# A change to a kernel

A Trainium2 kernel in Tile. Each change is traced through the code before it is run; then its result is given, and at the end why.

## The kernel

This version passes the check below. Parts that the changes do not touch are left out, as marked.

~~~python
from contextlib import ExitStack
import concourse.bass as bass
import concourse.tile as tile
from concourse import mybir
from concourse.masks import make_identity
from concourse._compat import with_exitstack
F32 = mybir.dt.float32
AF = mybir.ActivationFunctionType
OP = mybir.AluOpType
AX = mybir.AxisListType
PSUM = bass.MemoryType.PSUM
P = 128
# ... lines 13 to 34 left out
):
    nc = tc.nc
    B, N, F = x.shape
    C = N // P
    H, _, D = w_heads.shape
    G = min(8, B)
    NG = B // G
    F2 = 2 * F
    Q = P // 32
    const = ctx.enter_context(tc.tile_pool(name="const", bufs=1))
    xpool = ctx.enter_context(tc.tile_pool(name="xpool", bufs=1))
    tiny = ctx.enter_context(tc.tile_pool(name="tiny", bufs=4))
    ident = const.tile([P, P], F32, name="ident")
# ... lines 48 to 52 left out
    early = ctx.enter_context(tc.tile_pool(name="early", bufs=1))
# ... lines 54 to 57 left out
    xs = [xpool.tile([P, G, C, F], F32, name=f"x{g}") for g in range(NG)]
# ... lines 59 to 85 left out
    b_out2 = const.tile([P, 1], F32, name="b_out2")
    wh_sb = const.tile([P, H, D], F32, name="wh_sb")
# ... lines 88 to 94 left out
    for g in range(1, NG):
        load_x(g, 0, G)
    wo_sb = const.tile([P, H, F], F32, name="wo_sb")
    nc.sync.dma_start(wo_sb, w_out.rearrange("(h d) f -> d h f", d=D))
    bh_raw = setup.tile([H, D], F32, name="bh_raw")
    nc.gpsimd.dma_start(bh_raw, b_heads)
    wgv = setup.tile([P, F + 1], F32, name="wgv")
    bh = const.tile([P, H], F32, name="bh")
    m2 = const.tile([P, H, F], F32, name="m2")
    bh01 = const.tile([P, H], F32, name="bh01")
    wa1 = setup.tile([P, P], F32, name="wa1")
    adj_t_ctx = ExitStack()
    adj_t_pool = adj_t_ctx.enter_context(tc.tile_pool(name="adjt", bufs=1))
# ... lines 108 to 110 left out
    BC = B * C
# ... lines 112 to 114 left out
    least_out = const.tile([P, B // 2], F32, name="least_out")
# ... lines 116 to 120 left out
    def scales():
        own = tiny.tile([P, C], F32, name="own_edge")
        for c in range(C):
            d = row_pair("d")[:, 0, :P]
            nc.vector.scalar_tensor_tensor(
                d, adj_p[:, c, c], 1.0, ident, op0=OP.mult, op1=OP.mult,
# ... lines 127 to 134 left out
        nc.vector.tensor_tensor(root_d, root_d, root, OP.add)
        nc.vector.tensor_scalar(root_d, root_d, 0.5, None, op0=OP.mult)
        ones = row_pair("ones")[:, 0, :P]
        nc.vector.memset(ones, 1.0)
        ps = acc("urow_ps", [P, N])
        for c in range(C):
            d = row_pair("d")[:, 0, :P]
            nc.vector.tensor_scalar(d, ident, root_d[:, c : c + 1], None, op0=OP.mult)
# ... lines 143 to 145 left out
        nc.scalar.copy(urow, ps)
    def judge_rows(c):
        both, t = row_pair("edge"), row_pair("t")[:, 0]
# ... lines 149 to 161 left out
        nc.vector.tensor_reduce(
            sound[:, 2 + C + c : 3 + C + c], both.rearrange("p k n -> p (k n)"), AX.X, OP.min
        )
    def halves(k):
        return slice(k * F, (k + 1) * F)
    def row_pair(name):
        return pairs_of[0].tile([P, 2, N], F32, name=name, tag="row")
    acc_of, pairs_of = [], []
    def acc(name, shape):
        return acc_of[0].tile(shape, F32, name=name, tag=acc_of[1])
    def judge():
        own = tiny.tile([P, 1], F32, name="own")
        nc.vector.tensor_reduce(own, sound, AX.X, OP.min)
        ps = acc("own_ps", [1, P])
        nc.tensor.transpose(ps, own, ident)
        nc.vector.tensor_reduce(unsound, ps, AX.X, OP.min)
        nc.vector.tensor_scalar(unsound, unsound, 0.0, None, op0=OP.is_equal)
    def order_adj():
        for c in range(C):
            (nc.vector.tensor_copy if c % 2 == 0 else nc.scalar.copy)(
                adj_p[:, c], adj_raw[:, c].rearrange("p (q k) -> p k q", k=C)
            )
    def transpose_adj(ps):
        for k in range(C):
            pt = ps.tile([P, N], F32, name="pt", tag="ps")
            for c in range(C):
                nc.tensor.transpose(pt[:, c * P : (c + 1) * P], adj_p[:, c, k, :], ident)
            nc.scalar.copy(adj_t[:, k, :], pt)
    def gat_weights():
        pw = acc("wgT_ps", [P, F2])
        nc.tensor.transpose(pw, wg2, ident)
        for k in range(2):
            nc.scalar.copy(wgv[halves(k), :F], pw[halves(k), halves(k)])
        pa = acc("wa_ps", [P, 2])
        nc.tensor.matmul(pa, lhsT=wg2, rhs=a12, start=True, stop=True)
        wa = setup.tile([P, 2], F32, name="wa")
        nc.scalar.copy(wa, pa)
# ... lines 199 to 202 left out
        pz = acc("size_ps", [P, 2])
# ... lines 204 to 208 left out
    def flow_weights():
        whT = pairs_of[0].tile([P, H, 2, F], F32, name="whT", tag="row")
        pt = acc("whT_ps", [P, H, F])
        for h in range(H):
            nc.tensor.transpose(pt[:, h], wh_sb[:F, h, :], ident[:F, :F])
        for k in range(2):
            nc.scalar.copy(whT[:, :, k], pt)
        pm = acc("m2_ps", [P, H, F])
        for h in range(H):
# ... lines 218 to 223 left out
            )
        nc.scalar.copy(m2, pm)
        pb = acc("bh_ps", [P, H])
        nc.tensor.transpose(pb, bh_raw, ident[:H, :H])
        nc.scalar.copy(bh, pb)
        nc.scalar.mul(bh01, pb, 0.01)
        nc.vector.tensor_reduce(
            least[:, BC : BC + 1], m2.rearrange("p h f -> p (h f)"), AX.X, OP.min,
            apply_absolute_value=True,
        )
    def pair_transpose(ps_pool, sb_tile, h, tag, evac, ps_tag="ps"):
        pt = ps_pool.tile([P, N], F32, name=f"{tag}_ps", tag=ps_tag)
        for c in range(C):
            nc.tensor.transpose(pt[:, c * P : (c + 1) * P], h[:, c], ident)
# ... lines 238 to 251 stand in the diff
    ones = const.tile([P, 32], F32, name="ones32")
    nc.gpsimd.memset(ones, 1.0)
    class Pair:
        def begin(self):
# ... lines 256 to 276 stand in the diff
            ps = ps_s.tile([P, 2, N], F32, name="s_ps")
            self.s_ps[r] = ps
            for k in range(2):
                nc.tensor.matmul(
                    ps[:, k], lhsT=g[halves(k), r * P : (r + 1) * P], rhs=x[halves(k), :],
                    start=True, stop=True,
                )
        def maxima(self, r):
            if r == 0:
                self.begin()
            ps = self.s_ps.pop(r)
            self.p[r] = pbuf.tile([P, 2, N], F32, name="p_att")
            for k in range(2):
                at = k * C + r
                nc.vector.tensor_tensor_reduce(
                    out=self.p[r][:, k], in0=ps[:, k], in1=flow_neg[:, r], scale=-1.0,
                    scalar=BIG, op0=OP.add, op1=OP.min, accum_out=self.top[:, at : at + 1],
                )
        def spread_out(self):
            t = tiny.tile([P, 32], F32, name="top_t")
            nc.vector.transpose(t, self.top)
            self.top_row = dram.tile([2 * C, P], F32, name="top_row")
            for q in range(Q):
                nc.sync.dma_start(
                    self.top_row[:, q * 32 : (q + 1) * 32], t[q * 32 : q * 32 + 2 * C, :]
                )
        def spread_in(self):
            self.topb = wk.tile([P, 2, N], F32, name="topb")
            nc.sync.dma_start(
                self.topb.rearrange("p k n -> p (k n)"),
                self.top_row.rearrange("(o r) p -> o (r p)", o=1).to_broadcast([P, 2 * N]),
            )
        def shift(self, r):
            nc.gpsimd.tensor_tensor(self.p[r], self.p[r], self.topb, OP.subtract)
        def exps(self, r):
            nc.scalar.activation(self.p[r], self.p[r], AF.Exp, scale=-1.0)
        def values(self, j):
            if j == 0:
                self.av = ps_v.tile([P, N], F32, name="av")
            for k in range(2):
                nc.tensor.matmul(
                    self.av[halves(k), :], lhsT=self.v(k, j), rhs=self.p[j][:, k],
                    start=(j == 0), stop=(j == C - 1),
                )
        def totals(self):
            ps = ps_m.tile([P, N], F32, name="tot_ps", tag="m")
            for j in range(C):
                for k in range(2):
                    q = (2 * k + j % 2) * 32
                    nc.tensor.matmul(
                        ps[q : q + 32, :], lhsT=ones, rhs=self.p[j][:, k],
                        start=(j < 2), stop=(j >= 2),
                    )
            self.tot = wk.tile([P, N], F32, name="tot", bufs=1)
            nc.scalar.copy(self.tot, ps)
        def totals_out(self):
            self.tot_row = dram.tile([Q, N], F32, name="tot_row")
            for q in range(Q):
                nc.sync.dma_start(self.tot_row[q : q + 1, :], self.tot[q * 32 : q * 32 + 1, :])
        def totals_in(self):
            self.parts = tiny.tile([P, 2, 2, C], F32, name="parts")
            nc.sync.dma_start(
                self.parts.rearrange("p k h r -> p (k h) r"),
                self.tot_row.rearrange("q (p r) -> p q r", r=C),
            )
        def recips(self):
            rec = tiny.tile([P, 2, C], F32, name="rec_flow")
            nc.vector.tensor_reduce(
                rec, self.parts.rearrange("p k h r -> p k r h"), AX.X, OP.add
            )
            nc.vector.reciprocal(rec, rec)
            self.rec_row = dram.tile([2, N], F32, name="rec_row")
            nc.sync.dma_start(self.rec_row.rearrange("k (p r) -> p k r", r=C), rec)
        def recips_in(self):
            self.recb = wk.tile([P, N], F32, name="recb", bufs=1)
            for k in range(2):
                nc.sync.dma_start(
                    self.recb[halves(k), :], self.rec_row[k : k + 1].to_broadcast([F, N])
                )
# ... lines 356 to 367 stand in the diff
        hx = {}
        cat = {}
# ... lines 370 to 381 stand in the diff
                for c in range(C):
                    nc.scalar.activation(
# ... lines 384 to 391 stand in the diff
                h = Heads.hn[b]
                hs = Heads.hs[b] = early.tile([P, C, 2, F], F32, name="hs3", bufs=2)
                for c in range(C):
                    nc.scalar.mul(
                        hs[:, c], h[:, c, None].to_broadcast([P, 2, F]), root_d[:, c : c + 1]
                    )
# ... lines 398 to 481 stand in the diff
                nc.tensor.transpose(ps[:, c], self.gT[:, c * P : (c + 1) * P], ident)
# ... lines 483 to 525 stand in the diff
            n = src.shape[0]
            nc.tensor.transpose(ps[:rows, :n], src, ident[:n, :n])
            return ps[:rows, :n]
        own = tiny.tile([P, 1], F32, name="own")
        nc.vector.tensor_reduce(own, least, AX.X, OP.min)
        two = tiny.tile([1, 2], F32, name="two")
        nc.vector.tensor_reduce(two[:, 0:1], across(own, 1, "own_ps"), AX.X, OP.min)
        best = tiny.tile([B // 2, 2], F32, name="best")
        nc.vector.tensor_reduce(
            best,
            across(least_out, B // 2, "out_ps").rearrange("b (k f) -> b k f", k=2),
            AX.X, OP.max,
        )
        worst = tiny.tile([B // 2, 1], F32, name="worst")
        nc.vector.tensor_reduce(worst, best, AX.X, OP.min)
        nc.vector.tensor_reduce(
            two[:, 1:2], across(worst, 1, "worst_ps"), AX.X, OP.min
        )
        flag = tiny.tile([1, 1], F32, name="flag")
        nc.vector.tensor_reduce(flag, two, AX.X, OP.min)
        nc.vector.scalar_tensor_tensor(
# ... lines 547 to 629 stand in the diff
        tc.tile_pool(name="ln_a", bufs=3) as lnp,
        tc.tile_pool(name="h_a", bufs=6) as hap,
        tc.tile_pool(name="work_a", bufs=2) as work,
        tc.tile_pool(name="ps_a", bufs=4, space=PSUM) as ps_t,
        tc.tile_pool(name="ps_o", bufs=2, space=PSUM) as ps_o,
        tc.tile_pool(name="ps_g", bufs=2, space=PSUM) as ps_g,
    ):
        M = B // 2
        def pair_of(i):
            b = 2 * i
            return xs[b // G][:, b % G : b % G + 2]
        def centre(to, i):
            x4 = pair_of(i)
            mean = tiny.tile([P, 2, C], F32, name="mean", bufs=B // 2 + 12)
            nc.vector.tensor_reduce(mean, x4, AX.X, OP.add)
# ... lines 645 to 649 left out
        class Norm:
            def __init__(self, i):
                self.i = i
            def a(self):
                self.h = hap.tile([P, C, 2, F], F32, name="hn")
# ... lines 655 to 666 left out
        class Spread:
# ... lines 668 to 670 left out
            def add(self, n):
                nc.vector.tensor_reduce(self.var[:, len(self.norms)], n.sq, AX.X, OP.add)
                self.norms.append(n)
            def root(self):
                self.m = len(self.norms)
                if self.m:
                    self.std = tiny.tile([P, 4, 2, C], F32, name="std")
                    nc.scalar.activation(
                        self.std[:, : self.m], self.var[:, : self.m], AF.Sqrt,
                        bias=eps, scale=1.0 / F,
                    )
            def turn(self):
                if self.m:
                    rstd = tiny.tile([P, 4, 2, C], F32, name="rstd", bufs=B // 2 + 9)
# ... lines 685 to 694 left out
        def copied(p, tag):
            t = work.tile([P, N], F32, name=tag)
            nc.scalar.copy(t, p)
            return t
        def flipped(h, tag):
            return pair_transpose(
                ps_t, lambda n: work.tile([P, N], F32, name=n), h, tag, nc.scalar.copy
# ... lines 702 to 714 left out
        class Gat:
# ... lines 716 to 719 left out
            def prepare(self):
# ... lines 721 to 723 left out
                for b in range(2 * C):
                    for k in range(2):
                        nc.tensor.matmul(
                            self.wh_ps[b // C][halves(k), b % C],
                            lhsT=self.ht[halves(k), b * F : (b + 1) * F],
                            rhs=wgv[halves(k), :], start=True, stop=True,
                        )
                e1 = ps_t.tile([P, N], F32, name="e1_ps", tag="ps")
                for k in range(2):
                    nc.tensor.matmul(
                        e1[halves(k), :], lhsT=wa1[halves(k), :F], rhs=self.ht[halves(k), :],
# ... lines 735 to 738 left out
                for b in range(2):
                    e2 = self.wh_ps[b][:, :, F]
                    some = slice(b * C, (b + 1) * C)
                    nc.scalar.activation(self.v[:, some, F], e2, AF.Exp, scale=0.2)
                    nc.scalar.activation(self.q[:, some], e2, AF.Exp, scale=0.8)
                self.c = row_pair("c")[:, 0]
                nc.scalar.activation(self.c, e1, AF.Exp, scale=-0.8)
# ... lines 746 to 752 left out
            def scores(self, part):
                self.s = getattr(self, "s", []) + [row_pair("s") for b in range(C // 2)]
                for b in range(part * C, (part + 1) * C):
                    nc.vector.scalar_tensor_tensor(
                        self.s[b // 2][:, b % 2], self.c, self.q[:, b : b + 1],
                        mask_t[b // C][:, b % C], op0=OP.max, op1=OP.mult,
                    )
            def values(self, rows=range(C)):
                if 0 in rows:
                    self.acc = [
                        ps_g.tile([P, C, F + 1], F32, name="acc") for k in range(2)
                    ]
                for r in rows:
                    for b in range(2 * C):
                        for k in range(2):
                            nc.tensor.matmul(
                                self.acc[k][:, r],
                                lhsT=self.s[b // 2][halves(k), b % 2, r * P : (r + 1) * P],
                                rhs=self.v[halves(k), b],
                                start=(b == 0), stop=(b == 2 * C - 1),
                            )
# ... lines 774 to 815 left out
        def ends(i):
            po = project([(nt1b.pop(i), wl2[1])], "po1b")
            x4 = pair_of(i)
            for k in range(2):
                nc.vector.scalar_tensor_tensor(
                    x4[:, k], po[:, :, k, :], 0.0, x4[:, k], op0=OP.max, op1=OP.add
# ... lines 822 to 827 left out
        def slot(k, more):
            l0, l1 = 0 <= k < M, 0 <= k - 2 < M
            if l0:
                x2 = pair_of(k).rearrange("p k c f -> p (k c) f")
                nc.gpsimd.tensor_tensor(
                    x2, x2, bias0_b[:, None, :].to_broadcast([P, 2 * C, F]), OP.add
# ... lines 834 to 836 left out
            if k - 1 in po0:
                x4 = pair_of(k - 1)
                nc.vector.tensor_tensor(
                    x4, x4, po0.pop(k - 1).rearrange("p c k f -> p k c f"), OP.add
# ... lines 841 to 843 left out
            if n:
                n.a()
                n.square()
                some.append(n)
            if l1:
                h = n1.pop(k - 2).h
                nt1 = copied(neighbours(lambda c: h[:, c]), "nt1")
            if k - 4 in n2:
                gat[k - 4] = Gat(k - 4, n2.pop(k - 4).h)
                gat[k - 4].flip()
            u = gat.pop(k - 5, None)
            if u:
                u.scores(0)
            if k - 3 in nt1b:
                ends(k - 3)
            if l0:
                h0 = n0.pop(k).h
                ht0 = flipped(h0, "ht0")
            n = make(n2, k - 3)
            if n:
                n.a()
                n.square()
                some.append(n)
            if l0:
                nt0 = copied(neighbours(lambda c: h0[:, c]), "nt0")
            if u:
                u.scores(1)
# ... lines 871 to 875 left out
            if n:
                n.a()
                n.square()
                some.append(n)
# ... lines 880 to 882 left out
            for n in some:
                s.add(n)
            if u:
                u.values()
# ... lines 887 to 903 left out
        def fill(n):
            p = ps_t.tile([P, N], F32, name="fill_ps", tag="ps")
            for i in range(n):
                nc.tensor.matmul(p, lhsT=ident, rhs=adj_t[:, 0, :], start=True, stop=True)
        def drain():
            g2, g1, g0 = gat.pop(M - 4), Gat(M - 3, n2.pop(M - 3).h), None
            nt1b[M - 2] = copied(nt1b[M - 2], "nt1b")
            h = n1.pop(M - 1).h
            nt1 = copied(neighbours(lambda c: h[:, c]), "nt1")
            g1.flip()
            g2.scores(0)
# ... lines 915 to 918 left out
            g2.scores(1)
# ... lines 920 to 923 left out
            s.add(n)
            u = ended.pop()
            s.add(u)
            s.root()
            nt1b[M - 1] = copied(nt1b[M - 1], "nt1b")
            g2.values(range(C // 2))
# ... lines 930 to 933 left out
            g0 = Gat(M - 2, n2.pop(M - 2).h)
# ... lines 935 to 938 left out
            g2.values(range(C // 2, C))
            g1.scores(0)
            g0.flip()
            g2.read()
            g1.scores(1)
# ... lines 944 to 946 left out
            s.add(n)
            s.root()
            g1.values()
            s.turn()
            n.relu()
            last = Gat(M - 1, n2.pop(M - 1).h)
            last.flip()
            g0.weigh()
            g2.rest()
            g0.scores(0)
            g1.read()
            last.prepare()
            g0.scores(1)
            fill(6)
            g0.values()
            last.weigh()
            g1.rest()
# ... lines 964 to 971 stand in the diff
            last.values()
            g0.rest()
            s.add(g1)
            last.read()
            last.rest()
            fill(6)
            s.add(g0)
            s.add(last)
            s.root()
            s.turn()
            for n in (g2, g1, g0, last):
                flow_stats[n.i] = n.mean, n.rstd
        mask_t = [
# ... lines 985 to 987 left out
        def edges():
            for b in range(2):
                for k in range(2):
                    blocks = mask_t[b][:, k::2]
                    nc.vector.tensor_scalar(
                        blocks[halves(k)], adj_t[halves(k), b * C // 2 : (b + 1) * C // 2],
                        0.0, None, op0=OP.is_gt,
                    )
                    nc.sync.dma_start(blocks[halves(1 - k)], blocks[halves(k)])
# ... lines 997 to 1002 left out
        ):
            start()
            begun = {
                0: gat_weights,
                1: edges,
                2: masks,
                3: flow_weights,
                4: scales,
            }
            for c in range(C):
                begun[6 + 2 * c] = lambda c=c: judge_rows(c)
            begun[7 + 2 * C] = judge
            for k in range(M + 1):
                slot(k, begun.get(k))
            drain()
# ... lines 1018 to 1024 stand in the diff
    )
    ps_s = ctx.enter_context(tc.tile_pool(name="ps_s", bufs=2, space=PSUM))
    ps_m = ctx.enter_context(tc.tile_pool(name="ps_m", bufs=3, space=PSUM))
    ps_v = ctx.enter_context(tc.tile_pool(name="ps_v", bufs=1, space=PSUM))
    acc_of[:] = ps_m, "m"
    with tc.manual_schedule(
        engines={
            mybir.EngineType.PE,
            mybir.EngineType.DVE,
            mybir.EngineType.Activation,
            mybir.EngineType.Pool,
# ... lines 1036 to 1043 stand in the diff
    tc: tile.TileContext,
    x: bass.AP,
    adj: bass.AP,
    w_self: bass.AP,
    w_nbr: bass.AP,
    bias0: bass.AP,
    net_params: bass.AP,
    w_gat: bass.AP,
    a_gat: bass.AP,
    w_heads: bass.AP,
    b_heads: bass.AP,
    w_out: bass.AP,
    b_out: bass.AP,
    out: bass.AP,
):
    nc = tc.nc
    B, N, F = x.shape
    C = N // P
    H, _, D = w_heads.shape
    G = min(8, B)
    NG = B // G
    F2 = 2 * F
    const = ctx.enter_context(tc.tile_pool(name="const", bufs=1))
    xpool = ctx.enter_context(tc.tile_pool(name="xpool", bufs=1))
    tiny = ctx.enter_context(tc.tile_pool(name="tiny", bufs=4))
    adj_p = const.tile([P, C, C, P], F32, name="adj_p")
    setup_ctx = ExitStack()
    setup = setup_ctx.enter_context(tc.tile_pool(name="setup", bufs=1))
    adj_raw = setup.tile([P, C, N], F32, name="adj_raw")
    nc.sync.dma_start(adj_raw, adj.rearrange("(p c) m -> p c m", c=C))
    xs = []
    for g in range(NG):
        xg = xpool.tile([P, G, C, F], F32, name=f"x{g}")
        eng = nc.scalar if g % 2 == 0 else nc.sync
        eng.dma_start(xg, x[g * G : (g + 1) * G].rearrange("b (p c) f -> p b c f", c=C))
        xs.append(xg)
# ... lines 1080 to 1101 left out
    wh_sb = const.tile([P, H, D], F32, name="wh_sb")
    for k in range(2):
# ... lines 1104 to 1106 left out
        nc.gpsimd.dma_start(wh_sb[rows], w_heads.rearrange("h f d -> f h d"))
    wo_sb = const.tile([P, H, F], F32, name="wo_sb")
    nc.gpsimd.dma_start(wo_sb, w_out.rearrange("(h d) f -> d h f", d=D))
    bh_raw = setup.tile([H, D], F32, name="bh_raw")
    nc.gpsimd.dma_start(bh_raw, b_heads)
    ident = const.tile([P, P], F32, name="ident")
    make_identity(nc, ident)
# ... lines 1114 to 1121 left out
    bh = const.tile([P, H], F32, name="bh")
    adj_t_ctx = ExitStack()
    adj_t_pool = adj_t_ctx.enter_context(tc.tile_pool(name="adjt", bufs=1))
    adj_t = adj_t_pool.tile([P, C, N], F32, name="adj_t")
    with tc.tile_pool(name="ps_setup", bufs=2, space=PSUM) as ps:
        for k in range(C):
            pt = ps.tile([P, N], F32, name="pt")
            for c in range(C):
                nc.tensor.transpose(pt[:, c * P : (c + 1) * P], adj_p[:, c, k, :], ident)
            nc.vector.tensor_copy(adj_t[:, k, :], pt)
        pw = ps.tile([P, N], F32, name="pt")
        nc.tensor.transpose(pw[:, :P], wg2, ident)
        nc.vector.tensor_copy(wgT2, pw[:, :P])
        pb = ps.tile([P, N], F32, name="pt")
        nc.tensor.transpose(pb[:, :H], bh_raw, ident[:H, :H])
        nc.vector.tensor_copy(bh, pb[:, :H])
    def stats(pool, g):
        xg = xs[g]
        nb = G * C
        x3 = xg.rearrange("p b c f -> p (b c) f")
        mean = tiny.tile([P, nb], F32, name="mean", bufs=NG + 1)
        nc.vector.tensor_reduce(mean, x3, AX.X, OP.add)
# ... lines 1144 to 1150 left out
        nc.vector.tensor_reduce(var, sq, AX.X, OP.add)
        std = tiny.tile([P, nb], F32, name="std")
        nc.scalar.activation(std, var, AF.Sqrt, bias=eps, scale=1.0 / F)
# ... lines 1154 to 1156 left out
    def norm(pool, g, j, st):
        mean, rstd = st
        h = pool.tile([P, C, 2, F], F32, name="hn")
        for k in range(2):
            b = 2 * j + k
            cols = slice(b * C, (b + 1) * C)
            nc.vector.tensor_tensor(
                h[:, :, k, :], xs[g][:, b],
# ... lines 1165 to 1171 left out
    def pair_transpose(ps_pool, sb_pool, h, tag, evac):
        pt = ps_pool.tile([P, N], F32, name=f"{tag}_ps", tag="ps")
        for c in range(C):
            nc.tensor.transpose(pt[:, c * P : (c + 1) * P], h[:, c], ident)
        t = sb_pool.tile([P, N], F32, name=tag)
        evac(t, pt)
        return t
    gat_stats = []
    with (
        tc.tile_pool(name="ln_a", bufs=2) as lnp,
        tc.tile_pool(name="h_a", bufs=G // 2 + 2) as hap,
        tc.tile_pool(name="work_a", bufs=3) as wk,
        tc.tile_pool(name="ps_a", bufs=4, space=PSUM) as ps_t,
        tc.tile_pool(name="ps_o", bufs=4, space=PSUM) as ps_o,
    ):
        def neighbours(lhs, tag):
            p = ps_t.tile([P, N], F32, name=f"{tag}_ps", tag="ps")
# ... lines 1189 to 1207 left out
        for g in range(NG):
            xg = xs[g]
            st = stats(lnp, g)
            hs = [norm(hap, g, j, st) for j in range(G // 2)]
# ... lines 1212 to 1244 left out
    wk = ctx.enter_context(tc.tile_pool(name="work_b", bufs=2))
    ps_s = ctx.enter_context(tc.tile_pool(name="ps_s", bufs=2, space=PSUM))
    ps_t = ctx.enter_context(tc.tile_pool(name="ps_t", bufs=2, space=PSUM))
# ... lines 1248 to 1258 left out
    class Unit:
# ... lines 1260 to 1264 left out
        def exp(self, r, logits, sign):
            nc.scalar.activation(
# ... lines 1267 to 1269 left out
                bias=self.negmax[:, r : r + 1],
                scale=sign,
                accum_out=self.sum[:, r : r + 1],
            )
        def normalize(self):
            rec = tiny.tile([P, C], F32, name="rec")
            nc.vector.reciprocal(rec, self.sum)
            for r in range(C):
                nc.gpsimd.tensor_scalar(
                    self.p[:, r, :], self.p[:, r, :], rec[:, r : r + 1], 1.0,
                    op0=OP.mult, op1=OP.mult,
                )
        def transpose(self, j):
            if j == 0:
                self.pt = soft.tile([P, C, N], F32, name="pt_att")
            ps = ps_t.tile([P, N], F32, name="pt_ps")
            for r in range(C):
                nc.tensor.transpose(
                    ps[:, r * P : (r + 1) * P], self.p[:, r, j * P : (j + 1) * P], ident
                )
            nc.scalar.copy(self.pt[:, j, :], ps)
        def values(self, j):
            if self.wide:
                if j == 0:
                    self.av = ps_v.tile([P, N], F32, name="av", tag="av")
                nc.tensor.matmul(
                    self.av, lhsT=self.v(j), rhs=self.pt[:, j, :],
                    start=(j == 0), stop=(j == C - 1),
                )
            elif j == C - 1:
                self.av = ps_v.tile([P, C, F], F32, name="av_n", tag="av")
                for c in range(C):
                    for k in range(C):
                        nc.tensor.matmul(
                            self.av[:, c, :],
                            lhsT=self.pt[:, k, c * P : (c + 1) * P],
                            rhs=self.v(k),
                            start=(k == 0),
                            stop=(k == C - 1),
                        )
            if j == C - 1:
                self.end()
    def flow_rows(u, r, lhsT, rhs):
        ps = ps_s.tile([P, N], F32, name="s_ps")
        nc.tensor.matmul(ps, lhsT=lhsT, rhs=rhs, start=True, stop=True)
# ... lines 1315 to 1324 left out
    class Gat(Unit):
        pair = {}
# ... lines 1327 to 1383 left out
    class Head(Unit):
        wide = True
        cat = {}
        hx = {}
        def __init__(self, b, h):
            self.b, self.h = b, h
        def prep(self):
            b, h = self.b, self.h
            k = b % 2
            if h == 0:
                if k == 0:
                    hn = norm(wk, b // G, (b % G) // 2, flow_stats[b // G])
                    Head.hx[b // 2] = pair_transpose(
                        ps_p, wk, hn, "hx", nc.vector.tensor_copy
# ... lines 1398 to 1400 left out
            hx = Head.hx[b // 2][rows, :]
# ... lines 1402 to 1419 left out
        def end(self):
            o = wk.tile([P, N], F32, name="o_att")
            nc.scalar.activation(o, self.av, AF.Identity, bias=bh[:, self.h : self.h + 1])
            cat = wk.tile([P, N], F32, name="cat", bufs=H + 5)
            nc.vector.scalar_tensor_tensor(cat, o, 0.01, o, op0=OP.mult, op1=OP.max)
            Head.cat[self.b].append(cat)
    class Out(Unit):
        def __init__(self, b):
            self.b = b
        def prep(self):
            cat = Head.cat[self.b]
            pt = ps_p.tile([F, N], F32, name="g_ps", tag="ps")
# ... lines 1432 to 1435 left out
            self.gT = wk.tile([F, N], F32, name="gT")
# ... lines 1437 to 1458 left out
    def run(units):
        units = units + [None] * 3
# ... lines 1461 to 1476 left out
    with tc.tile_pool(name="ln_c", bufs=1) as lnp:
# ... lines 1478 to 1486 left out
def gnn_stack_kernel(tc: tile.TileContext, *args: bass.AP):
    nc = tc.nc
    with tc.tile_pool(name="flag", bufs=1) as pool:
# ... lines 1490 to 1500 left out
def kernel(**inputs):
# ... lines 1502 to 1507 left out
    arrays, args = {}, []
    for name in _INS:
        a = _np.ascontiguousarray(inputs[name])
        arrays[f"in_{name}_dram"] = a
        args.append(
            nc.dram_tensor(
# ... lines 1514 to 1517 left out
    args.append(nc.dram_tensor("out_0_dram", shape, _mybir.dt.float32, kind="ExternalOutput").ap())
# ... lines 1519 to 1522 left out
~~~

## The check

Each version is built for the chip and then run in the instruction-level simulator with its race detector on. The run must end, and the outputs must be finite and agree with the reference within bounds. A version can fail by a data race, a semaphore race, a deadlock, NaN or inf, wrong values, a read of memory that it has not written, or a refusal by the build. The simulator fills memory that was never written with NaN and refuses most reads of bytes that still belong to an earlier tile. Tile gives a tile its slot at its first write; tiles of one tag take their slots in the order in which the code first writes them, while other ready work may be reordered; a deadlock over slots is found when the kernel is built.

## Change 1, to the kernel above

~~~diff
--- before.py
+++ after.py
@@ -238,14 +238,8 @@
         t = sb_tile(tag)
         evac(t, pt)
         return t
-    SUB = 7
-    EX = SUB + 1
-    TOT = EX + C
-    INV = TOT + 3
-    VA = TOT + 2
-    END = VA + C - 1
-    LATE = 6
-    ROOM = END // C + 2
+    LATE = 5
+    ROOM = 6
     tops = [const.tile([P, 32], F32, name=f"top{i}") for i in range(2)]
     for t in tops:
         nc.gpsimd.memset(t, 0.0)
@@ -256,21 +250,29 @@
             self.p = {}
             self.top = tops[0]
             tops.append(tops.pop(0))
-        def prep_pe(self, step):
+        def features(self, step):
             pass
-        def prep_late(self, step):
+        def make_hx(self):
+            pass
+        def make_g(self):
+            pass
+        def make_gs(self):
             pass
         def make_v(self):
             pass
-        def make_gs(self):
+        def y_pe(self):
             pass
-        def leads(self, off):
-            return False
-        def row_halves(self, off):
+        def y_act(self):
             pass
-        def end_pe(self, step):
+        def y_dve(self):
             pass
-        def end_late(self, step):
+        def back(self):
+            pass
+        def back_dve(self):
+            pass
+        def back_pool(self):
+            pass
+        def store(self):
             pass
         def scores(self, r):
             g, x = self.terms()
@@ -356,12 +358,6 @@
         def normalize(self):
             self.o = wk.tile([P, N], F32, name="o_att")
             nc.vector.tensor_tensor(self.o, self.av, self.recb, OP.mult)
-        def back_pe(self, t):
-            self.back_ps = ps_m.tile([P, C, 2, F], F32, name="back_ps", tag="m")
-            for c in range(C):
-                nc.tensor.transpose(
-                    self.back_ps[:, c], t[:, c * P : (c + 1) * P], ident
-                )
     class Heads(Pair):
         hn = {}
         hs = {}
@@ -370,12 +366,12 @@
         def __init__(self, b, i):
             self.b, self.i = b, i
             self.s_ps = {}
-        def prep_late(self, step):
+        def features(self, step):
             b = self.b
-            if self.i or not -4 <= step <= -2:
+            if self.i:
                 return
             mean, rstd = (t[:, b % 2] for t in flow_stats[b // 2])
-            if step == -4:
+            if step == 0:
                 less = tiny.tile([P, C], F32, name="less")
                 nc.scalar.mul(less, mean, -1.0)
                 h = Heads.hn[b] = early.tile([P, C, F], F32, name="hn3", bufs=3)
@@ -384,8 +380,6 @@
                         h[:, c], xs[b // G][:, b % G, c], AF.Relu, bias=less[:, c : c + 1],
                         scale=1.0,
                     )
-            elif step == -3:
-                h = Heads.hn[b]
                 for c in range(C):
                     nc.scalar.mul(h[:, c], h[:, c], rstd[:, c : c + 1])
             else:
@@ -398,84 +392,77 @@
                 nc.vector.tensor_reduce(
                     least[:, b * C : (b + 1) * C], h, AX.X, OP.max
                 )
-        def prep_pe(self, step):
-            b, i = self.b, self.i
-            if step == -1 and i == 0:
-                Heads.hx[b] = pair_transpose(
+        def make_hx(self):
+            if self.i == 0:
+                Heads.hx[self.b] = pair_transpose(
                     acc_of[0], lambda n: early.tile([P, N], F32, name=n, bufs=2),
-                    Heads.hs.pop(b), "hx", nc.scalar.copy, acc_of[1],
-                )
-        def leads(self, off):
-            return off == END + 1 or off == -C and self.i % 2 == 0
-        def row_halves(self, off):
-            b, i = self.b, self.i
-            if off == -C:
-                pss = [acc("g_ps", [P, N]) for k in range(2)]
-                for k in range(2):
-                    u = self.pair[k]
-                    u.x = Heads.hx[b]
-                    u.hnv = Heads.hn[b]
-                    nc.tensor.matmul(
-                        pss[k],
-                        lhsT=m2[halves(k), 2 * u.i : 2 * u.i + 2, :].rearrange(
-                            "p h f -> p (h f)"
-                        ),
-                        rhs=u.x[halves(k), :],
-                        start=True,
-                        stop=True,
-                    )
-                for k in range(2):
-                    u = self.pair[k]
-                    u.g = early.tile([P, N], F32, name="g", bufs=3)
-                    nc.scalar.copy(u.g, pss[k])
-            else:
-                pss = []
-                for k in range(2):
-                    h = 2 * i + k
-                    ps = ps_m.tile([P, N], F32, name="y_ps", tag="m")
-                    nc.tensor.matmul(
-                        ps, lhsT=wh_sb[halves(k), h, :], rhs=self.o[halves(k), :],
-                        start=True, stop=True,
-                    )
-                    pss.append(ps)
-                self.y = pss
-                self.cat = row_pair("cat")
-                for k in range(2):
-                    h = 2 * i + k
-                    nc.scalar.activation(
-                        self.cat[:, k], pss[k], AF.Identity, bias=bh01[:, h : h + 1], scale=0.01
-                    )
-                    Heads.cat[b, h] = self.cat[:, k]
+                    Heads.hs.pop(self.b), "hx", nc.scalar.copy, acc_of[1],
+                )
+        def make_g(self):
+            if self.i % 2:
+                return
+            b = self.b
+            pss = [acc("g_ps", [P, N]) for k in range(2)]
+            for k in range(2):
+                u = self.pair[k]
+                u.x = Heads.hx[b]
+                u.hnv = Heads.hn[b]
+                nc.tensor.matmul(
+                    pss[k],
+                    lhsT=m2[halves(k), 2 * u.i : 2 * u.i + 2, :].rearrange(
+                        "p h f -> p (h f)"
+                    ),
+                    rhs=u.x[halves(k), :],
+                    start=True,
+                    stop=True,
+                )
+            for k in range(2):
+                u = self.pair[k]
+                u.g = early.tile([P, N], F32, name="g", bufs=3)
+                nc.scalar.copy(u.g, pss[k])
+        def y_pe(self):
+            self.y = []
+            for k in range(2):
+                ps = ps_m.tile([P, N], F32, name="y_ps", tag="m")
+                nc.tensor.matmul(
+                    ps, lhsT=wh_sb[halves(k), 2 * self.i + k, :], rhs=self.o[halves(k), :],
+                    start=True, stop=True,
+                )
+                self.y.append(ps)
+        def y_act(self):
+            self.cat = row_pair("cat")
+            for k in range(2):
+                h = 2 * self.i + k
+                nc.scalar.activation(
+                    self.cat[:, k], self.y[k], AF.Identity, bias=bh01[:, h : h + 1], scale=0.01
+                )
+                Heads.cat[self.b, h] = self.cat[:, k]
+        def y_dve(self):
+            for k in range(2):
+                h = 2 * self.i + k
+                nc.vector.scalar_tensor_tensor(
+                    self.cat[:, k], self.y[k], bh[:, h : h + 1], self.cat[:, k],
+                    op0=OP.add, op1=OP.max,
+                )
         def terms(self):
             return self.g, self.x
         def v(self, k, j):
             return self.hnv[:, j, :]
-        def end_late(self, step):
-            if step == 1:
-                for k in range(2):
-                    h = 2 * self.i + k
-                    nc.vector.scalar_tensor_tensor(
-                        self.cat[:, k], self.y[k], bh[:, h : h + 1], self.cat[:, k],
-                        op0=OP.add, op1=OP.max,
-                    )
     class Out(Pair):
         def __init__(self, b):
             self.b = b
             self.s_ps = {}
-        def product(self, off):
-            b = self.b
-            h = off + 2 * C + 4
+        def product(self, h):
             if h == 0:
                 self.gps = ps_m.tile([P, N], F32, name="gT_ps", tag="m")
-            if 0 <= h < H:
-                for k in range(2):
-                    nc.tensor.matmul(
-                        self.gps[halves(k), :], lhsT=wo_sb[:, h, :],
-                        rhs=Heads.cat[b + k, h], start=(h == 0), stop=(h == H - 1),
-                    )
-            if h == H - 1:
-                self.gT = wk.tile([P, N], F32, name="gT", bufs=LATE + 1)
-                nc.scalar.copy(self.gT, self.gps)
+            for k in range(2):
+                nc.tensor.matmul(
+                    self.gps[halves(k), :], lhsT=wo_sb[:, h, :],
+                    rhs=Heads.cat[self.b + k, h], start=(h == 0), stop=(h == H - 1),
+                )
+        def keep_product(self):
+            self.gT = wk.tile([P, N], F32, name="gT", bufs=LATE + 1)
+            nc.scalar.copy(self.gT, self.gps)
         def make_v(self):
             ps = ps_m.tile([P, C, P], F32, name="gV_ps", tag="m")
             for c in range(C):
@@ -483,43 +470,42 @@
             self.gV = wk.tile([P, C, P], F32, name="gV", bufs=1)
             nc.scalar.copy(self.gV, ps)
         def make_gs(self):
-            self.gs = wk.tile([P, N], F32, name="gs", bufs=1)
+            self.gs = wk.tile([P, N], F32, name="gs")
             nc.gpsimd.tensor_tensor(self.gs, self.gT, urow, OP.mult)
-        def prep_late(self, step):
-            if step == 2:
-                nc.vector.tensor_reduce(
-                    least_out[:, self.b // 2 : self.b // 2 + 1], self.gT, AX.X, OP.min,
-                    apply_absolute_value=True,
-                )
+            nc.vector.tensor_reduce(
+                least_out[:, self.b // 2 : self.b // 2 + 1], self.gT, AX.X, OP.min,
+                apply_absolute_value=True,
+            )
         def terms(self):
             return self.gs, self.gs
         def v(self, k, j):
             return self.gV[:, j, halves(k)]
-        def end_pe(self, step):
-            if step == 1:
-                nc.scalar.activation(self.o, self.o, AF.Identity, bias=b_out2, scale=1.0)
-            elif step == 2:
-                self.back_pe(self.o)
-                self.y = row_pair("y")
-                self.w = self.y[:, 1].rearrange("p (c k f) -> p c k f", k=2, c=C)
-                nc.scalar.activation(
-                    self.w, self.back_ps, AF.Copy, bias=-1.0, scale=0.01
-                )
-        def end_late(self, step):
-            if step == 0 and self.b == B - 2:
-                any_zero()
-            elif step == 2:
-                y = self.y[:, 0].rearrange("p (c k f) -> p c k f", k=2, c=C)
-                nc.vector.scalar_tensor_tensor(
-                    y, self.back_ps, -1.0, self.w, op0=OP.add, op1=OP.max
-                )
-                for k in range(2):
-                    nc.gpsimd.tensor_tensor(
-                        y[:, :, k], y[:, :, k], xs[self.b // G][:, self.b % G + k], OP.add
-                    )
-                    nc.sync.dma_start(
-                        out[self.b + k].rearrange("(p c) f -> p c f", c=C), y[:, :, k]
-                    )
+        def y_act(self):
+            nc.scalar.activation(self.o, self.o, AF.Identity, bias=b_out2, scale=1.0)
+        def back(self):
+            self.ps = ps_m.tile([P, C, 2, F], F32, name="back_ps", tag="m")
+            for c in range(C):
+                nc.tensor.transpose(self.ps[:, c], self.o[:, c * P : (c + 1) * P], ident)
+            y = row_pair("y")
+            self.y, self.w = (
+                y[:, k].rearrange("p (c k f) -> p c k f", k=2, c=C) for k in range(2)
+            )
+            nc.scalar.activation(self.w, self.ps, AF.Copy, bias=-1.0, scale=0.01)
+        def back_dve(self):
+            nc.vector.scalar_tensor_tensor(
+                self.y, self.ps, -1.0, self.w, op0=OP.add, op1=OP.max
+            )
+        def back_pool(self):
+            for k in range(2):
+                nc.gpsimd.tensor_tensor(
+                    self.y[:, :, k], self.y[:, :, k],
+                    xs[self.b // G][:, self.b % G + k], OP.add,
+                )
+        def store(self):
+            for k in range(2):
+                nc.sync.dma_start(
+                    out[self.b + k].rearrange("(p c) f -> p c f", c=C), self.y[:, :, k]
+                )
     def any_zero():
         def across(src, rows, name):
             ps = ps_m.tile([P, P], F32, name=name, tag="m")
@@ -547,83 +533,80 @@
             again, flag, 0.0, unsound, op0=OP.is_equal, op1=OP.max
         )
     def planned(units, products):
-        units = units + [None] * ROOM
-        def at(k, off, span=C):
-            for u in range(len(units)):
-                if units[u] and 0 <= k - u * C - off < span:
-                    yield units[u], k - u * C - off
-        def led_in(k):
-            for u, j in at(k, -3 * C, 3 * C + END + 5):
-                if u.leads(j - 3 * C):
-                    yield u, j - 3 * C
-        def slot(k):
-            for u, r in at(k, -1):
-                u.scores(r)
-            for u, r in at(k, SUB):
-                u.shift(r)
-            for u, j in at(k, -3, 1):
-                u.make_gs()
-            for u, r in at(k, EX):
-                u.exps(r)
-            for u, off in list(led_in(k)):
-                u.row_halves(off)
-            for u, j in at(k, TOT, 1):
-                u.totals()
-            for u, j in at(k, VA):
-                u.values(j)
-            for u, j in at(k, VA - 1, 1):
-                u.make_v()
-            for n, u in products:
-                u.product(k - n * C)
-            for u, j in at(k, -3 * C, 3 * C):
-                u.prep_pe(j - 2 * C)
-            for u, j in at(k, END, 5):
-                u.end_pe(j)
-            for u, j in at(k, C, 1):
-                u.spread_in()
-            for u, j in at(k, TOT + 1, 1):
-                u.totals_out()
-            for u, j in at(k, TOT + 2, 1):
-                u.totals_in()
-            for u, j in at(k, INV + 1, 1):
-                u.recips_in()
-            for u, r in at(k, 0):
-                u.maxima(r)
-            for u, j in at(k, C - 1, 1):
-                u.spread_out()
-            for u, j in at(k, INV, 1):
-                u.recips()
-            for u, j in at(k, END, 1):
-                u.normalize()
-            for u, j in at(k, END, 5):
-                u.end_late(j)
-            for u, j in at(k, -3 * C, 3 * C):
-                u.prep_late(j - 2 * C)
-        return slot
+        class Nothing:
+            def __getattr__(self, name):
+                return lambda *args: None
+        nothing = Nothing()
+        def period(t):
+            def unit(lag):
+                return units[t - lag] if 0 <= t - lag < len(units) else nothing
+            now, ahead = unit(0), unit(-1)
+            for r in range(2):
+                now.scores(r)
+            unit(4).y_pe()
+            unit(2).shift(2)
+            unit(2).exps(2)
+            unit(4).y_act()
+            unit(2).shift(3)
+            unit(2).exps(3)
+            unit(3).totals_out()
+            unit(1).spread_in()
+            unit(3).totals_in()
+            for r in range(2):
+                now.maxima(r)
+            unit(4).y_dve()
+            unit(3).recips()
+            unit(3).recips_in()
+            unit(5).back_pool()
+            ahead.make_gs()
+            unit(5).store()
+            for j in range(C):
+                unit(3).values(j)
+            for u, h in products.get(t, ()):
+                u.product(h)
+                if h == H - 1:
+                    u.keep_product()
+            ahead.make_g()
+            unit(-2).make_hx()
+            unit(2).make_v()
+            unit(4).back()
+            for r in range(2):
+                unit(1).shift(r)
+                unit(1).exps(r)
+            for r in range(2, C):
+                now.scores(r)
+            for r in range(2, C):
+                now.maxima(r)
+            now.spread_out()
+            unit(4).back_dve()
+            unit(3).normalize()
+            unit(2).totals()
+            unit(-3).features(0)
+            unit(-3).features(1)
+            if t == len(units) + 1:
+                any_zero()
+        return period
     flow = []
     due = []
-    products = []
+    products = {}
     late = []
     for b in range(B):
         heads = [Heads(b, i) for i in range(H // 2)]
+        if b % 2 == 1:
+            out_unit = Out(b - 1)
         for i, u in enumerate(heads):
             u.pair = heads[i // 2 * 2 : i // 2 * 2 + 2]
+            if b % 2 == 1:
+                products[len(flow) + 4] = [(out_unit, 2 * i), (out_unit, 2 * i + 1)]
             flow.append(u)
             if due and len(flow) >= due[0][0]:
-                out_unit = Out(due.pop(0)[1])
-                products.append((len(flow), out_unit))
-                if out_unit.b < B - 2 - 2 * LATE:
-                    flow.append(out_unit)
-                else:
-                    late.append(out_unit)
+                v = due.pop(0)[1]
+                (flow if v.b < B - 2 - 2 * LATE else late).append(v)
         if b % 2 == 1:
-            due.append((len(flow) + LATE, b - 1))
-    due.pop()
-    last = Out(B - 2)
-    flow += late
-    products.append((len(flow), last))
-    flow.append(last)
-    flow_slot = planned(flow, products)
+            due.append((len(flow) + LATE, out_unit))
+    flow += late + [due.pop()[1]]
+    assert not due and len(late) == LATE
+    flow_period = planned(flow, products)
     flow_stats = [None] * (B // 2)
     with (
         tc.tile_pool(name="pairs_a", bufs=H + 3) as pairs,
@@ -964,8 +947,8 @@
             last.scores(0)
             s = Spread()
             s.add(g2)
-            for i in range(-3 * C, -1):
-                flow_slot(i)
+            for i in range(-3, 0):
+                flow_period(i)
             g0.read()
             last.scores(1)
             fill(3)
@@ -1018,7 +1001,7 @@
     adj_t_ctx.close()
     setup_ctx.close()
     pairs_of[:] = [ctx.enter_context(tc.tile_pool(name="pairs_b", bufs=H + 1))]
-    pbuf = ctx.enter_context(tc.tile_pool(name="pbuf", bufs=4 * C - 1))
+    pbuf = ctx.enter_context(tc.tile_pool(name="pbuf", bufs=4 * C - 2))
     wk = ctx.enter_context(tc.tile_pool(name="work_b", bufs=2))
     dram = ctx.enter_context(
         tc.tile_pool(name="dram", bufs=4, space=bass.MemoryType.DRAM)
@@ -1036,8 +1019,8 @@
             mybir.EngineType.SP,
         }
     ):
-        for k in range(-1, (len(flow) + ROOM) * C):
-            flow_slot(k)
+        for k in range(len(flow) + ROOM):
+            flow_period(k)
 @with_exitstack
 def general_form(
     ctx: ExitStack,
~~~

### Trace

1. The diff, hunk by hunk.
- Constants: `LATE` 6→5, `ROOM` fixed at 6.
- `Pair`: new empty hooks; `back_pe` removed.
- `Heads.features`: step 0 is Relu plus the `rstd` multiply into `hn3`; step 1 writes `hs3` and `least`.
- `make_hx`, `make_g`, `y_pe`, `y_act`, `y_dve`: old bodies split; PSUM tag "m", tag "row".
- `Out`: `product`/`keep_product` on `gT_ps` ("m") and `gT` (bufs `LATE + 1` = 6); `gs` gets 2 slots; the `least_out` write moves into `make_gs`; the tail is split.
- `planned`: one period per unit; `any_zero` at `len(units) + 1`.
- List building: `products` keyed by head index + 4; new assert.
- `drain` runs periods -3..-1.
- `pbuf` 4C-1→4C-2; the main loop runs over periods.

2. Sizes. `halves` span 128 partitions, so F = 64. `shift(2)`, `shift(3)` and `range(2, C)` imply C = 4, N = 512. H and B are not printed. `pair = heads[i // 2 * 2 : ...]` needs H/2 even. The old `h = off + 2 * C + 4` starts a product 12 slots before the unit, which suits H = 8; that value is used below. `ps_m` has 3 slots, `pairs_b` H+1 = 9, `pbuf` 14.

3. List building with H = 8, four heads per b. The entry `due` made after odd b fires when `len(flow) >= L + 5`. The next even b brings L+4; the first head of the following odd b brings L+5, so it pops there. The last entry, B-2, never fires and is popped at the end. `late` holds v.b ≥ B-12 that fired: B-12, B-10, B-8, B-6, B-4, five entries. The assert holds. `out_unit` is rebound per odd b and the tuples hold the object, so each product goes to its own `Out`.

4. Does `product` find `Heads.cat`? Head u at index n has key n+4, and `unit(4).y_act()` and `y_dve()` run earlier in period n+4. The even-b heads finished at least four periods before. The reads follow the finished writes.

5. Lifetime of `gps`. It is allocated at h == 0 in period n0+4 and read by `keep_product` at h == 7. Heads of odd b sit at n0, then an `Out` is inserted at n0+1, then n0+2..n0+4. Keys: n0+4, n0+6, n0+7, n0+8. So `gps` holds one "m" slot across five periods, where the old code held it over eight slots, about two periods. Two slots remain for everything else during that time.

6. Can two slots carry a period? Order of "m" allocations: `y_ps`×2 (start), freed after `y_dve`; `gps`; `g_ps`×2, freed by the ACT copies that follow; `hx_ps`, freed by its copy; `gV_ps`; `back_ps`, freed by `back_dve`; `tot_ps`, freed by its copy.
- `y_ps`×2 take both free slots. Their readers `y_act`, `y_dve` come before the next allocation in program order.
- `g_ps`×2 need both; both are free after `y_dve`; the copies need a `g` slot.
- `back_ps` plus `gps` leave one slot. `scores` use `ps_s`. `back_dve` precedes `totals`.
- `tot_ps` is copied to `tot` at once; the next `y_pe` follows.
Every release depends on instructions written earlier than the allocation that waits. A second `gps` starts eight or more periods later. No cycle here.

7. `pbuf`, 14 slots. Unit u allocates p0,p1 then p2,p3 in period u; the last reads are `values` in u+3. In period t, the first two `maxima` run before `unit(3).values`: live are units t-3, t-2, t-1 (12) plus 2 = 14. It fits exactly. `maxima(2..3)` follow `values(j)` for all j, which frees four tiles. `values` does not depend on those later maxima.

8. Tag "row", 9 slots. Each head unit takes one `cat` pair. Even-b cats (4) live until the products of matching h; odd-b cat i is freed in its own period together with even cat i. Peak: 4 + 1; the one `y` tile living from `back` at lag 4 to `store` at lag 5 comes when at most 3 + 1 cats are live. In the tail only `y` tiles: at most two. Within 9.

9. `gT`, 6 slots. Read by `make_gs` (lag -1) and `make_v` (lag 2). Late outs B-12..B-4 and B-2 are six tiles live at the end. Is B-14's `gT` freed before the sixth allocation? It runs in the flow while b = B-11, long before. Six fit. Is the last `gT` ready? Last head at index L0-1 gives `keep_product` in L0+3; Out(B-2) stands at L0+5, `make_gs` in L0+4. Ordered. For an ordinary `Out`: last head at L-1, keep in L+3, the unit at index L+5, `make_gs` in L+4. Also ordered.

10. Single-slot tiles and `av`. `tot`: written at the end of u+2, read by `totals_out` at the start of u+3. `recb`: written in u+3, read by `normalize` in u+3. `av`: `values` and `normalize` in the same period. `gV`: written at lag 2, after the previous out's `values` (lag 3) in the same period. `o_att` (2): written at lag 3, read at lag 4 before the next-but-one allocation. `topb` (2): `spread_in` at lag 1 follows `unit(2).shift(2..3)`. `gs` (2): written at lag -1, read in period 0. `tops` alternate; `spread_out` reads in the same period. All close.

11. Softmax order. `shift/exps` 0,1 run at lag 1 after `spread_in`; 2,3 at lag 2, before `totals` at the end of lag 2. `recips_in` precedes `normalize`. Out's `y_act` adds `b_out2` before `back`.

12. `early` tiles. `hn3` (3): written at lag -3 of head 0, read by `values` until head 3's lag 3, about ten periods; successive b start four or five periods apart. Tile b+3 is written at ≥ n+9 at the period's end; tile b's last read is at ≤ n+4+3. Fits. `hx` (2): b+2 written at ≥ n+6, b last scored at ≤ n+4. `g` (3): `make_g` for heads 2,3 runs in the period of the unit before head 2, after scores 0,1 only. Without an insert that unit is head 1: g0 was freed in the previous period, so g2 takes the third slot and g3 takes g0's. Fits exactly. `hs3` is consumed one period after its write.

13. Prologue in `drain`. t=-3: `features` of unit 0, needing `flow_stats[0]`, whose assignment lines are left out; the old loop read it at the same call site. t=-2: `make_hx`; t=-1: `make_g`. Both go through `acc_of`. `unit(2).make_v`, `ahead.make_gs` resolve to `nothing` or empty hooks, so no later pool is touched. Unit 4's `features` run at t=1, in the second phase.

14. `any_zero` at t = len+1. All `least_out` columns are written by len-2, all `least` columns earlier. No `gps` is open (closed at L0+3 = len-3). Its PSUM tiles are read right after each transpose. The last unit's `store` falls at len+4 < len+6. The accumulation of `gps` uses start at h == 0 per half; halves lie in different quadrants, which the Trainium skill's page PSUM — Partial Sum Buffer states are independent, and the live tile keeps its bank alone.

15. Space: `gs` +2 KiB, `pbuf` -4 KiB, `gT` -2 KiB per partition; the total shrinks.

16. Weighing. No traced path yields a race, stale read or slot cycle. The riskiest new access is the long-held `gT_ps` slot beside `y_ps`×2 and `g_ps`×2, closed by `unit(4).y_dve()` and the `tot` copy standing before the next allocations; `pbuf` at exactly 14 is closed by `unit(3).values(j)` preceding `maxima(2..3)`. The residual risk is a slot deadlock from these exact fits. The forecast is a pass.

Verdict before the run: it passes the check (chance of passing: 77 in 100).

### Result

The version passed the check. It also gave the right result on a Trainium2 chip.

## Why change 1 passed

A near version deadlocked:

~~~text
DeadlockException: Deadlock detected!
Tile gs_14712 (needed by I-14713, InstTensorTensor from kernel.py::474) is waiting for a slot of tag 'gs' (without tag= or offset=, a tile's tag is its name) of pool 'work_b' (bufs=1); all of that tag's slots are held by gs_13914.
If the tiles on a line above must be live at the same time, raise bufs= for their tag or give some of them another tag.
  line 1502, in kernel: with _tile.TileContext(nc) as tc:
~~~

From that version to this one:

~~~diff
--- before.py
+++ after.py
@@ -471,5 +471,5 @@
             nc.scalar.copy(self.gV, ps)
         def make_gs(self):
-            self.gs = wk.tile([P, N], F32, name="gs", bufs=1)
+            self.gs = wk.tile([P, N], F32, name="gs")
             nc.gpsimd.tensor_tensor(self.gs, self.gT, urow, OP.mult)
             nc.vector.tensor_reduce(
@@ -559,4 +559,5 @@
             unit(3).recips_in()
             unit(5).back_pool()
+            ahead.make_gs()
             unit(5).store()
             for j in range(C):
@@ -566,5 +567,4 @@
                 if h == H - 1:
                     u.keep_product()
-                    u.make_gs()
             ahead.make_g()
             unit(-2).make_hx()
~~~

The tightest place is the lifetime of `gs`. It is read by its unit's `scores` in that unit's own period. The passing version writes it with `ahead.make_gs()`, one period before the unit, and drops `bufs=1`, so it takes the 2 slots of `work_b`. The last six units of `flow` are `Out`s back to back. In period t, `gs` of t+1 is written before `now.scores(2..3)` read `gs` of t, so two tiles are live and two slots exist.

The near version called `u.make_gs()` right after `keep_product()` with `bufs=1`. The five `late` outs finish their products long before they are scored, the last out two periods before. The first such `gs` holds the only slot until the tail. The next one is written earlier in program order than those `scores`, and the engines run under `tc.manual_schedule`. This matches the message: `gs_14712` waits for tag 'gs' of `work_b` (bufs=1), held by `gs_13914`; the two are likely consecutive late outs.

The rule comes from the message: tiles of one tag that must be live together need that many slots. With two slots the move of the call is needed. The early call alone keeps up to five tiles live, more than two slots hold (that variant not run). The deadlock arose at build, so no program reached a chip.

The trace in hindsight. The forecast was right. Step 10 closed it: `gs` has 2 slots, written at lag -1 and read in period 0. Step 16 did not rank it among the risks.

False steps:
- Step 9, "six tiles live at the end": the `gT` of B-12 is last read by `make_v` in L0+2, and that of B-2 is written in L0+3, so at most five are live; six slots still suffice.


Steps 2, 3, 5, 8, 9 and 12 rested on a guessed H = 8; step 13 on left-out lines. The pass settles the exact fits of `pbuf`, "m" and `g` in the build.

To carry over. When a schedule defers some units to a tail, count for each tag the tiles live between first write and last read, including deferred and back-to-back units, and compare the count with `bufs`.
